# A change to a kernel

A Trainium2 kernel in raw Bass. Each change is traced through the code before it is run; then its result is given, and at the end why.

## The inputs

The reference program's inputs, by name, type and shape:

~~~text
L0_attn_x: float32 [8, 256, 128]
L0_attn_W_in: float32 [256, 128]
L0_attn_W_conv: float32 [128, 1, 4]
L0_attn_b_conv: float32 [128]
L0_attn_W_xproj: float32 [32, 128]
L0_attn_W_dt: float32 [128, 128]
L0_attn_b_dt: float32 [128]
L0_attn_A_log: float32 [128, 16]
L0_attn_ln_gamma: float32 [128]
L0_attn_ln_beta: float32 [128]
L0_attn_W_out: float32 [128, 128]
L0_attn_b_out: float32 [128]
L0_ffn_gate_w: float32 [8, 128]
L0_ffn_gate_up_w: float32 [8, 1024, 128]
L0_ffn_down_w: float32 [8, 128, 512]
~~~

## The kernel

This version passes the check below. Parts that the changes do not touch are left out, as marked.

~~~python
from contextlib import ExitStack
import concourse.bass as bass
from concourse import mybir
ALU = mybir.AluOpType
ACT = mybir.ActivationFunctionType
AX = mybir.AxisListType
F32 = mybir.dt.float32
F32R = mybir.dt.float32r
BF16 = mybir.dt.bfloat16
I32 = mybir.dt.int32
I16 = mybir.dt.int16
U32 = mybir.dt.uint32
P = 128
B, L, D = 8, 256, 128
T = B * L
C = T // P
GROUPS, GC = 4, C // 4
GT = GC * P
E, F, TOPK = 8, 512, 2
FC = F // P
J = TOPK * C
NT = (T * TOPK - E) // P + E
RING = 3
HEAD = 5
LOOPS = (NT - 1 - HEAD) // RING
GU = 2 * F
WCOLS = GU + FC * D
N = 16
TAPS = 4
PAD = TAPS
BLEN = L + PAD
EPS = 1e-5
BC_PARTS = 3
BCR = BC_PARTS * 2 * N
IN_BANK, Z_BANK, DECAY_BANK = 2, 4, 4
DT_BANK, BC_BANK = (6, 6, 6, 0), (7, 7, 7, 1)
Y_BANK = (0, 1, 7, 6)
TURN_BANK = (0, 0, 0)
LOGITS_BANK = (2, 2, 2, 4)
ARRIVALS = 4
DVE_EXPERTS = (2, 3)
POOL_EXPERTS = tuple(e for e in range(E) if e not in DVE_EXPERTS)
ACT_GROUPS = 2
DVE_DELTAS = 3
SPARE_BANK = 5
LAG = 4
K_IOTA, K_TRI, K_CENTRE, K_IDENT = 0, P, 2 * P, 3 * P
K_TILE = 4 * P
K_BLOCK = K_TILE + C
K_P = K_BLOCK + J
K_SEL = K_P + 1
K_COLS = K_SEL + 2 * N
V_BCONV, V_BDT, V_GAMMA, V_BETA, V_CONV = 0, 1, 2, 3, 4
V_ALOG = V_CONV + TAPS
V_COLS = V_ALOG + N
M_INX, M_INZ, M_DT, M_OUT, M_BOUT, M_BC = 0, D, 2 * D, 3 * D, 4 * D, 5 * D
M_GATE = M_BC + BCR
M_COLS = M_GATE + E
assert GU == 2 * FC * D
assert HEAD + LOOPS * RING == NT - 1
def past(value):
    return not isinstance(value, int) or value > 0
def tile_steps(engine, step):
    for i in range(1, HEAD):
        step(i, i % RING)
    with engine.Fori(0, LOOPS) as m:
        for u in range(RING):
            step(m * RING + (HEAD + u), (HEAD + u) % RING)
    step(NT - 1, (NT - 1) % RING)
def macaron_block(nc, x_in, experts_in, consts_in, vectors_in, mats_in, out):
    with ExitStack() as ctx:
        def sb(name, shape, dt=F32):
            return ctx.enter_context(nc.sbuf_tensor(name, shape, dt))
        def sem(name):
            return ctx.enter_context(nc.semaphore(name))
        xn_dram = [nc.dram_tensor(f"xn_rows_{l}", (T, D), F32).ap() for l in range(2)]
        y_dram = [nc.dram_tensor(f"expert_rows_{l}", (TOPK * T, D), F32).ap() for l in range(2)]
        ps = ctx.enter_context(nc.psum_tensor("ps", [P, 8, 512], F32))
        consts = sb("consts", [P, K_COLS])
        vectors = sb("vectors", [P, V_COLS])
        mats = sb("mats", [P, M_COLS])
        ident = consts[:, K_IDENT:K_IDENT + P]
        tri_b = sb("tri_b", [P, P], BF16)
        ones_b = sb("ones_b", [P, P], BF16)
# ... lines 85 to 129 left out
        JP = J // GROUPS
# ... lines 131 to 161 left out
        delta = xn[:].rearrange("p c d -> p (c d)")
        hc = shared[:, 0:4 * GT].rearrange("p (r t) -> p r t", r=4)
        silu = shared[:, 4 * GT:6 * GT].rearrange("p (r t) -> p r t", r=2)
        soft = shared[:, 0:4 * GT]
# ... lines 166 to 181 left out
        xn_turned, xnT_ready = sem("xn_turned"), sem("xnT_ready")
        xn_stored = [sem(f"xn_stored_{g}") for g in range(GROUPS)]
        logits_ready, ldiff_ready, e2_ready = sem("logits_ready"), sem("ldiff_ready"), sem("e2_ready")
        picked_ready, prefix_ready = sem("picked_ready"), sem("prefix_ready")
        onehot_ready, onehot_used = sem("onehot_ready"), sem("onehot_used")
        ids_ready, index_ready = sem("ids_ready"), sem("index_ready")
        gathered = [sem(f"gathered_{r}") for r in range(RING)]
        scattered = [sem(f"scattered_{r}") for r in range(RING)]
        x_turned, xT_hi_done, xT_ready = sem("x_turned"), sem("xT_hi_done"), sem("xT_ready")
        gate_done, gelu_done = sem("gate_done"), sem("gelu_done")
        up_done, hact_done = sem("up_done"), sem("hact_done")
        h_turned, hT_hi_done, hT_ready = sem("h_turned"), sem("hT_hi_done"), sem("hT_ready")
        down_done, ya_done, y_ready = sem("down_done"), sem("ya_done"), sem("y_ready")
        y_loaded = [sem(f"y_loaded_{g}") for g in range(GROUPS)]
        y_scaled = [sem("y_scaled_by_act"), sem("y_scaled_by_pool")]
        x_moved = sem("x_moved")
        xz_done, silu_done, gate_ready = sem("xz_done"), sem("silu_done"), sem("gate_ready")
        proj_done, abs_done, exp_done, log_done = sem("proj_done"), sem("abs_done"), sem("exp_done"), sem("log_done")
        pos_done = sem("pos_done")
        dg_ready, bc_hi_done, bc_rest_done, bc_mid_done, bc_ready = (
            sem("dg_ready"), sem("bc_hi_done"), sem("bc_rest_done"), sem("bc_mid_done"), sem("bc_ready"))
        cb_added, decay_padded, delta_ready = sem("cb_added"), sem("decay_padded"), sem("delta_ready")
        pool_delta_ready, pool_dg_ready = sem("pool_delta_ready"), sem("pool_dg_ready")
        b_spread, c_spread, c_copied, decay_ready = sem("b_spread"), sem("c_spread"), sem("c_copied"), sem("decay_ready")
        bx_ready, h_ready, hc_ready, hc_summed = sem("bx_ready"), sem("h_ready"), sem("hc_ready"), sem("hc_summed")
        yT_ready, y_turned, out_done, out_added = sem("yT_ready"), sem("y_turned"), sem("out_done"), sem("out_added")
        out_scaled_s = sem("out_scaled")
        yvar_ready, yrstd_ready = sem("yvar_ready"), sem("yrstd_ready")
        stored = sem("stored")
        def spread(ap, axis, shape):
            return ap.unsqueeze(axis).to_broadcast(shape)
        def batch_pair(q):
            return xnT[:, 2 * q:2 * q + 2, PAD:BLEN]
        def grp(g):
            return slice(g * GC, (g + 1) * GC)
        def wait_normalised(engine, s, g):
            if s == 2 and g >= ACT_GROUPS:
                engine.wait_ge(xn_last_ready, g - ACT_GROUPS + 1)
            else:
                engine.wait_ge(xn_ready, s * GROUPS + g + 1)
        def w_rest(engine, e, done):
            engine.wait_ge(w_hi_done, e + 1)
            come = arrival[e % ARRIVALS]
            engine.tensor_tensor(w_lo[:, e, :], come[:, 0:GU], w_hi[:, e, :].bitcast(F32), ALU.subtract)
            engine.tensor_tensor(w_down[:, e, :, 1, :], come[:, GU:WCOLS].rearrange("p (f d) -> p f d", f=FC),
                                 w_down[:, e, :, 0, :].bitcast(F32), ALU.subtract).then_inc(done, 1)
        block = ctx.enter_context(nc.Block())
        @block.sync
        def _(sp):
            for g in range(GROUPS):
                sp.dma_start(x[:, grp(g), :], x_in[:, grp(g), :]).then_inc(x_loaded[g], 16)
                if g == 0:
                    sp.dma_start(consts[:], consts_in).then_inc(consts_in_s, 16)
            sp.dma_start(mats[:], mats_in).then_inc(mats_in_s, 16)
            sp.dma_start(vectors[:], vectors_in).then_inc(vectors_in_s, 16)
            for e in range(ARRIVALS):
                sp.dma_start(arrival[e], experts_in[:, e, :]).then_inc(w_loaded[e], 16)
            for l in range(2):
                rows = xn_dram[l].rearrange("(c p) d -> p c d", p=P)
                y_rows = y_dram[l].rearrange("(k c p) d -> p k c d", k=TOPK, p=P)
                for g in range(GROUPS):
                    wait_normalised(sp, 2 * l, g)
                    sp.dma_start(rows[:, grp(g), :], xn[:, grp(g), :]).then_inc(xn_stored[g], 16)
                if l == 0:
                    for e in range(ARRIVALS, E):
                        before = e - ARRIVALS
                        sp.wait_ge(w_hi_done, before + 1)
                        if before in DVE_EXPERTS:
                            sp.wait_ge(w_lo_by_dve, DVE_EXPERTS.index(before) + 1)
                        else:
                            sp.wait_ge(w_lo_by_pool, POOL_EXPERTS.index(before) + 1)
                        sp.dma_start(arrival[e % ARRIVALS], experts_in[:, e, :]).then_inc(w_loaded[e % ARRIVALS], 16)
# ... lines 254 to 263 left out
        def _(pool):
            order = [0]
            def chain(ins):
                order[0] += 1
                ins.then_inc(pool_order, 1)
                pool.wait_ge(pool_order, order[0])
# ... lines 270 to 274 left out
            def rsqrt(s, g):
                v = grp(g)
                pool.wait_ge(var_ready, s * GROUPS + g + 1)
                pool.tensor_tensor(rstd[:, v], var_e[:, v], neg_half[:, v], ALU.pow).then_inc(rstd_ready, 1)
            def rsqrt_y(g):
                v = grp(g)
                pool.wait_ge(yvar_ready, g + 1)
                pool.tensor_tensor(yrstd[:, v], var_y[:, v], neg_half[:, v], ALU.pow).then_inc(yrstd_ready, 1)
            def ffn(l):
                t0 = l * NT
                def get(t):
                    r = t % RING
                    if t >= RING:
                        pool.wait_ge(x_turned, t0 + t - RING + 1)
                    pool.indirect_dma_start(
                        out=xg[:, r, :], out_offset=None, in_=xn_dram[l],
                        in_offset=bass.IndirectOffsetOnAxis(ap=get_i[:, t:t + 1].bitcast(U32), axis=0),
                        bounds_check=T - 1, oob_is_err=False).then_inc(gathered[r], 16)
                def put(t):
                    pool.wait_ge(y_ready, t0 + t + 1)
                    pool.indirect_dma_start(
                        out=y_dram[l], in_=ysb[:, t % RING, :], in_offset=None,
                        out_offset=bass.IndirectOffsetOnAxis(ap=put_i[:, t:t + 1].bitcast(U32), axis=0),
                        bounds_check=TOPK * T - 1, oob_is_err=False).then_inc(scattered[t % RING], 16)
                pool.wait_ge(index_ready, l + 1)
                for g in range(GROUPS):
# ... lines 301 to 310 left out
            def scale_experts(l, g):
                pool.wait_ge(y_loaded[g], 16 * TOPK * (l + 1))
                pool.tensor_tensor(ybuf[g][:, 1], ybuf[g][:, 1],
                                   spread(half_w[:, 1, grp(g)], 2, [P, GC, D]), ALU.mult).then_inc(y_scaled[1], 1)
            def mamba():
# ... lines 316 to 336 left out
                def step(k, n, ring_new):
                    pool.wait_ge(h_ready, k + 1)
                    pool.wait_ge(c_copied, k + 1)
                    if not ring_new:
                        pool.wait_ge(hc_summed, k - 3)
                    pool.tensor_tensor(hc[:, n % 4, :], hs[:, n % 4, :], c_row[:, n % 4, :],
                                       ALU.mult).then_inc(hc_ready, 1)
                for n in range(N):
                    step(n, n, n < 4)
                with pool.Fori(1, GROUPS) as q:
                    for n in range(N):
                        step(q * N + n, n, False)
            for g in range(GROUPS):
                rsqrt(0, g)
# ... lines 351 to 362 left out
        def _(act):
            def copy_turned(s, g):
                act.wait_ge(xn_turned, s * GROUPS + g + 1)
                nc.scalar.copy(batch_pair(g), ps[:, TURN_BANK[s] + g % 2, :].rearrange("p (b t) -> p b t", b=2)
                               ).then_inc(xnT_ready, 1)
            order = [0]
            def normalise(g):
                act.wait_ge(shift_ready, g + 1)
                act.wait_ge(xn_stored[g], 16)
                for c in range(g * GC, (g + 1) * GC):
                    i = nc.scalar.activation(xn[:, c, :], x[:, c, :], ACT.Identity, bias=shift[:, c:c + 1],
                                             scale=rstd[:, c:c + 1])
                i.then_inc(xn_ready, 1)
            def scale_output(q):
                act.wait_ge(yrstd_ready, q + 1)
                act.wait_ge(out_done, q + 1)
                for c in range(GC):
                    i = nc.scalar.activation(out_scaled[:, q, c * P:(c + 1) * P], ps[:, 2 + q, c * P:(c + 1) * P],
                                             ACT.Copy, scale=yrstd[:, q * GC + c:q * GC + c + 1])
                i.then_inc(out_scaled_s, 1)
            def scale_experts(l, g):
                act.wait_ge(y_loaded[g], 16 * TOPK * (l + 1))
                for c in range(GC):
                    i = nc.scalar.activation(ybuf[g][:, 0, c, :], ybuf[g][:, 0, c, :], ACT.Copy,
                                             scale=half_w[:, 0, g * GC + c:g * GC + c + 1])
                i.then_inc(y_scaled[0], 1)
            def load_table(function, i):
                nc.scalar.activation(table_use[:, i:i + 1], consts[:, 0:1], function)
            def split_weights(e):
                act.wait_ge(w_loaded[e % ARRIVALS], 16 * (e // ARRIVALS + 1))
                come = arrival[e % ARRIVALS]
                nc.scalar.copy(w_hi[:, e, :], come[:, 0:GU])
                nc.scalar.copy(w_down[:, e, :, 0, :], come[:, GU:WCOLS].rearrange("p (f d) -> p f d", f=FC)
                               ).then_inc(w_hi_done, 1)
# ... lines 397 to 401 left out
                def x_hi(t, r):
                    act.wait_ge(x_turned, t0 + t + 1)
                    if past(t0 + t - RING + 1):
                        act.wait_ge(up_done, t0 + t - RING + 1)
                    nc.scalar.copy(xT_hi[:, r, :], ps[:, 0, 0:P]).then_inc(xT_hi_done, 1)
                def act_gelu(t):
                    act.wait_ge(gate_done, t0 + t + 1)
                    if past(t0 + t):
                        act.wait_ge(hact_done, 2 * (t0 + t))
                    nc.scalar.activation(gelu, ps[:, 1, :], ACT.Gelu).then_inc(gelu_done, 1)
                def h_hi(t, r):
                    act.wait_ge(h_turned, t0 + t + 1)
                    if past(t0 + t - RING + 1):
                        act.wait_ge(down_done, t0 + t - RING + 1)
                    nc.scalar.copy(hT_hi[:, r, :], ps[:, 3, :]).then_inc(hT_hi_done, 1)
                def y_first(t):
                    act.wait_ge(down_done, t0 + t + 1)
                    if past(t0 + t):
                        act.wait_ge(y_ready, t0 + t)
                    nc.scalar.copy(ya[:], ps[:, 4, 0:D]).then_inc(ya_done, 1)
                def step(i, r):
                    if not (isinstance(i, int) and i == NT - 1):
                        x_hi(i + 1, (r + 1) % RING)
                    h_hi(i - 1, (r - 1) % RING)
                    act_gelu(i)
                    if not (isinstance(i, int) and i == 1):
                        y_first(i - 2)
# ... lines 429 to 435 left out
            def mamba():
                def input_silu(q):
                    act.wait_ge(xz_done, q + 1)
                    if q >= 2:
                        act.wait_ge(gate_ready, q - 1)
                    nc.scalar.activation(silu[:, q % 2, :], ps[:, IN_BANK + q % 2, :], ACT.Silu,
                                         bias=vectors[:, V_BCONV:V_BCONV + 1]).then_inc(silu_done, 1)
                def split_bc(q):
                    cols = slice(q * GT, (q + 1) * GT)
                    act.wait_ge(proj_done, q + 1)
                    if q < GROUPS - 1:
                        nc.scalar.copy(bc[0:BCR, cols], ps[0:BCR, BC_BANK[q], :]).then_inc(bc_hi_done, 1)
                    nc.scalar.activation(soft[:, cols], ps[:, DT_BANK[q], :], ACT.Abs,
                                         bias=vectors[:, V_BDT:V_BDT + 1]).then_inc(abs_done, 1)
                    if q < GROUPS - 1:
                        act.wait_ge(bc_rest_done, q + 1)
                        nc.scalar.copy(bc[0:2 * 2 * N, cols], bc_rest).then_inc(bc_mid_done, 1)
                def exp_minus(cols, groups):
                    act.wait_ge(abs_done, groups)
                    nc.scalar.activation(soft[:, cols], soft[:, cols], ACT.Exp, scale=-1.0).then_inc(exp_done, 1)
# ... lines 456 to 476 left out
                def decay(q, n):
                    from_delta = delta[:, bass.ds(q * GT, GT)].rearrange("p (b t) -> p b t", b=2)[:, :, 1:L]
                    to = ps[:, DECAY_BANK + n % 2, :].rearrange("p (b t) -> p b t", b=2)[:, :, 1:L]
                    nc.scalar.activation(to, from_delta, ACT.Exp, scale=neg_a[:, n:n + 1]).then_inc(decay_ready, 1)
                def copy_c(k, n, first, ring_new):
                    act.wait_ge(c_spread, k + 1)
                    if not ring_new:
                        act.wait_ge(hc_ready, k - 3)
                    if not first:
                        act.wait_ge(h_ready, k)
                    nc.scalar.copy(c_row[:, n % 4, :], ps[:, 2 + n % 2, :]).then_inc(c_copied, 1)
                act.wait_ge(decay_padded, 1)
                act.wait_ge(delta_ready, 1)
# ... lines 490 to 496 left out
                with act.Fori(1, GROUPS - 1) as q:
                    for n in range(N):
                        copy_c(q * N + n, n, False, False)
                        decay(q + (n + 1) // N, (n + 1) % N)
                for n in range(N):
                    copy_c((GROUPS - 1) * N + n, n, False, False)
                    if n + 1 < N:
                        decay(GROUPS - 1, n + 1)
# ... lines 505 to 532 left out
        def _(pe):
            def keep_clock(n, bank=SPARE_BANK):
                for _ in range(n):
                    pe.matmul(ps[:, bank, :], ones_b[:], spread(ones_b[:], 1, [P, F // P, P]), start=True, stop=True)
            def turn_group(s, g):
                wait_normalised(pe, s, g)
                if g >= 2:
                    pe.wait_ge(xnT_ready, s * GROUPS + g - 1)
                for c in range(GC):
                    t = pe.transpose(ps[:, TURN_BANK[s] + g % 2, c * P:(c + 1) * P], xn[:, g * GC + c, :], ident)
                t.then_inc(xn_turned, 1)
            gu_hi, gu_lo = (w[:].rearrange("p e w -> p (e w)") for w in (w_hi, w_lo))
            dn_hi_lo = w_down[:].rearrange("p e f s d -> p (e f s d)")
            def split_product(acc, x_hi, x_lo, w_cols):
                pe.matmul(acc, x_hi, gu_hi[:, w_cols], start=True, stop=False)
                pe.matmul(acc, x_hi, gu_lo[:, w_cols], start=False, stop=False)
                return pe.matmul(acc, x_lo, gu_hi[:, w_cols], start=False, stop=True)
            def logits(l, g):
                pe.wait_ge(xnT_ready, 2 * l * GROUPS + g + 1)
                for c in range(GC):
                    at = 2 * g + c // 2, PAD + (c % 2) * P
                    m = pe.matmul(ps[:, LOGITS_BANK[g], (g * GC + c) * E:(g * GC + c + 1) * E],
                                  xnT[:, at[0], at[1]:at[1] + P], mats[:, M_GATE:M_GATE + E],
                                  start=True, stop=True)
                m.then_inc(logits_ready, 1)
            def route(l):
                pe.wait_ge(picked_ready, l + 1)
                flat = picked[:].rearrange("p c e -> p (c e)")
                w = (C + 1) * E
                pe.matmul(ps[:, 3, 0:w], tri_b[:], flat, start=True, stop=False)
                for s in range(1, C + 1):
                    m = pe.matmul(ps[:, 3, s * E:w], ones_b[:], flat[:, 0:w - s * E], start=False, stop=(s == C))
                m.then_inc(prefix_ready, 1)
                for g in range(GROUPS):
# ... lines 567 to 572 left out
            def ffn(l):
                t0 = l * NT
                def turn_x(t, r, n):
                    pe.wait_ge(gathered[r], (l * (NT // RING) + n + 1) * 16)
                    if past(t0 + t):
                        pe.wait_ge(xT_ready, t0 + t)
                    pe.transpose(ps[:, 0, 0:P], xg[:, r, :], ident).then_inc(x_turned, 1)
                def gate_p(t, r):
                    pe.wait_ge(xT_ready, t0 + t + 1)
                    if past(t0 + t):
                        pe.wait_ge(gelu_done, t0 + t)
                    split_product(ps[:, 1, :], xT_hi[:, r, :], xT_lo[:, r, :],
                                  bass.ds(weights_at(r), F)).then_inc(gate_done, 1)
                def up_p(t, r):
                    if past(t0 + t):
                        pe.wait_ge(hact_done, 2 * (t0 + t))
                    split_product(ps[:, 2, :], xT_hi[:, r, :], xT_lo[:, r, :],
                                  bass.ds(weights_at(r) + F, F)).then_inc(up_done, 1)
                def turn_h(t):
                    if past(t0 + t):
                        pe.wait_ge(hT_ready, t0 + t)
                    for f in range(FC):
                        if f % 2 == 0:
                            pe.wait_ge(hact_done, 2 * (t0 + t) + f // 2 + 1)
                        m = pe.transpose(ps[:, 3, f * P:(f + 1) * P], hact[:, f * P:(f + 1) * P], ident)
                    m.then_inc(h_turned, 1)
                def down_p(t, r):
                    pe.wait_ge(hT_ready, t0 + t + 1)
                    if past(t0 + t):
                        pe.wait_ge(y_ready, t0 + t)
                    for f in range(FC):
                        w = weights_at(r) + 2 * f * D
                        pe.matmul(ps[:, 4, 0:2 * D], hT_hi[:, r, f * P:(f + 1) * P], dn_hi_lo[:, bass.ds(w, 2 * D)],
                                  start=(f == 0), stop=False, skip_group_check=True)
                        m = pe.matmul(ps[:, 4, 0:D], hT_lo[:, r, f * P:(f + 1) * P], dn_hi_lo[:, bass.ds(w, D)],
                                      start=False, stop=(f == FC - 1), skip_group_check=True)
                    m.then_inc(down_done, 1)
                def read_expert(t, r):
                    pe.reg_load(weights_reg[r], weights_i[0:1, bass.ds(t, 1)])
                def weights_at(r):
                    return pe.snap(weights_reg[r], min_val=0, max_val=(E - 1) * GU)
                pe.wait_ge(index_ready, l + 1)
                pe.wait_ge(w_lo_by_dve, len(DVE_EXPERTS))
                pe.wait_ge(w_lo_by_pool, len(POOL_EXPERTS))
                keep_clock(8)
                read_expert(0, 0)
                read_expert(1, 1)
# ... lines 620 to 623 left out
                def step(i, r):
                    after, before = (r + 1) % RING, (r + 1) % RING
                    if not (isinstance(i, int) and i == NT - 1):
                        n = (i + 1) // RING if isinstance(i, int) else turns_before(i, r)
                        turn_x(i + 1, after, n)
                    turn_h(i - 1)
                    gate_p(i, r)
                    up_p(i, r)
                    if not (isinstance(i, int) and i == 1):
                        down_p(i - 2, before)
                    if not (isinstance(i, int) and i == NT - 1):
                        read_expert(i + 1, after)
                def turns_before(i, r):
                    return loop_m[0] + (HEAD + (r - HEAD) % RING + 1) // RING
                loop_m = [None]
                for i in range(1, HEAD):
                    step(i, i % RING)
# ... lines 641 to 644 left out
                step(NT - 1, (NT - 1) % RING)
                turn_h(NT - 1)
                down_p(NT - 2, (NT - 2) % RING)
                down_p(NT - 1, (NT - 1) % RING)
            def mamba():
                def through_w_in(q):
                    if q >= 2:
                        pe.wait_ge(gate_ready, q - 1)
                    pe.wait_ge(xnT_ready, GROUPS + q + 1)
                    for k in range(TAPS):
                        start = PAD - TAPS + 1 + k
                        pe.matmul(ps[:, IN_BANK + q % 2, :], conv_w[:, k, :], xnT[:, 2 * q:2 * q + 2, start:start + L],
                                  start=(k == 0), stop=(k == TAPS - 1))
                    pe.matmul(ps[:, Z_BANK + q % 2, :], mats[:, M_INZ:M_INZ + D], batch_pair(q),
                              start=True, stop=True).then_inc(xz_done, 1)
                def through_w_dt(q):
                    cols = slice(q * GT, (q + 1) * GT)
                    pe.wait_ge(gate_ready, q + 1)
                    if 0 < q < GROUPS - 1:
                        pe.wait_ge(abs_done, q)
                        pe.wait_ge(pos_done, q)
                    pe.matmul(ps[0:BCR, BC_BANK[q], :], mats[:, M_BC:M_BC + BCR], gate[:, cols], start=True, stop=True)
                    pe.matmul(ps[:, DT_BANK[q], :], mats[:, M_DT:M_DT + D], gate[:, cols],
                              start=True, stop=True).then_inc(proj_done, 1)
                pe.wait_ge(x_moved, 1)
                keep_clock(7)
                for j in range(GROUPS + 2):
                    if 1 <= j < GROUPS + 1:
                        through_w_in(j - 1)
                    if j < GROUPS:
                        turn_group(1, j)
                    if j >= 2:
                        through_w_dt(j - 2)
                def spread_bc(q, n, first):
                    k = q * N + n
                    if not first:
                        pe.wait_ge(bx_ready, k - 1)
                    pe.matmul(ps[:, n % 2, :], sel_b[0:BCR, n:n + 1].to_broadcast([BCR, P]),
                              bc[0:BCR, bass.ds(q * GT, GT)], start=True, stop=True).then_inc(b_spread, 1)
                    if not first:
                        pe.wait_ge(c_copied, k - 1)
                    pe.matmul(ps[:, 2 + n % 2, :], sel_b[0:BCR, N + n:N + n + 1].to_broadcast([BCR, P]),
                              bc[0:BCR, bass.ds(q * GT, GT)], start=True, stop=True).then_inc(c_spread, 1)
                def sum_states(q, n, first):
                    k = q * N + n
                    pe.wait_ge(hc_ready, k + 1)
                    if n == 0 and not first:
                        pe.wait_ge(yT_ready, q)
                    pe.matmul(ps[:, 6, :], ident, hc[:, n % 4, :], start=(n == 0), stop=(n == N - 1)
                              ).then_inc(hc_summed, 1)
                pe.wait_ge(bc_ready, GROUPS)
                for n in range(LAG):
                    spread_bc(0, n, n < 2)
                keep_clock(9, BC_BANK[0])
                for n in range(N):
                    sum_states(0, n, True)
                    spread_bc((n + LAG) // N, (n + LAG) % N, False)
                with pe.Fori(1, GROUPS - 1) as q:
                    for n in range(N):
                        sum_states(q, n, False)
                        spread_bc(q + (n + LAG) // N, (n + LAG) % N, False)
                def y_rows(q):
                    pe.wait_ge(yT_ready, q + 1)
                    for c in range(GC):
                        m = pe.transpose(ps[:, Y_BANK[q], c * P:(c + 1) * P], y_chunk(q, c), ident)
                    m.then_inc(y_turned, 1)
                def through_w_out(q):
                    for c in range(GC):
                        m = pe.matmul(ps[:, 2 + q, c * P:(c + 1) * P], y_chunk(q, c), out_w[:], start=True, stop=True)
                    m.then_inc(out_done, 1)
                def y_chunk(q, c):
                    return xnT[:, 2 * q + c // 2, PAD + (c % 2) * P:PAD + (c % 2 + 1) * P]
                for n in range(N):
                    if n == N - 1:
                        pe.wait_ge(bx_ready, GROUPS * N)
                        for q in range(GROUPS - 1):
                            y_rows(q)
                        pe.wait_ge(c_copied, GROUPS * N)
                        through_w_out(0)
                        through_w_out(1)
                    sum_states(GROUPS - 1, n, False)
                    if n + LAG < N:
                        spread_bc(GROUPS - 1, n + LAG, False)
                pe.wait_ge(h_ready, GROUPS * N)
                through_w_out(2)
                y_rows(GROUPS - 1)
                through_w_out(3)
                for g in range(GROUPS + 1):
                    if g < GROUPS:
                        turn_group(2, g)
                    if g:
                        logits(1, g - 1)
            weights_reg = [pe.alloc_register(f"weights_{r}") for r in range(RING)]
            pe.wait_ge(consts_in_s, 16)
            pe.wait_ge(xnT_padded, 1)
            for g in range(GROUPS + 1):
                if g < GROUPS:
                    turn_group(0, g)
                if g:
                    pe.wait_ge(mats_in_s, 16)
                    logits(0, g - 1)
            pe.wait_ge(consts_ready, 1)
            for k in range(TAPS):
                m = pe.transpose(ps[:, 5, k * P:(k + 1) * P], conv_rows[:, k, :], ident)
            m.then_inc(setup_mm, 1)
            pe.matmul(ps[:, 6, 0:P], consts[:, K_CENTRE:K_CENTRE + P], out_g[:], start=True, stop=True).then_inc(setup_mm, 1)
            pe.matmul(ps[:, 7, 0:P], beta_b[:], mats[:, M_OUT:M_OUT + D], start=True, stop=True).then_inc(setup_mm, 1)
            route(0)
            ffn(0)
            mamba()
            route(1)
            ffn(1)
        @block.vector
        def _(dve):
            order = [0]
            def chain(ins):
                order[0] += 1
                ins.then_inc(dve_order, 1)
                dve.wait_ge(dve_order, order[0])
            def statistics(rows, g, ready_sem, var=var_e):
                for c in range(GC):
                    i = dve.bn_stats(stats[:, g * GC + c, :], rows(c))
                chain(i)
                for c in range(GC):
                    i = dve.bn_aggr(mv[:, g * GC + c, :], stats[:, g * GC + c, :])
                chain(i)
                dve.tensor_scalar(var[:, grp(g)], mv[:, grp(g), 1], EPS, None, ALU.add).then_inc(ready_sem, 1)
            def input_statistics(g):
                statistics(lambda c: x[:, g * GC + c, :], g, var_ready)
            def normalise(s, g):
                dve.wait_ge(rstd_ready, s * GROUPS + g + 1)
                if s:
                    dve.wait_ge(xn_stored[g], 16)
                for c in range(g * GC, (g + 1) * GC):
                    i = dve.tensor_scalar(xn[:, c, :], x[:, c, :], mv[:, c, 0:1], rstd[:, c:c + 1],
                                          ALU.subtract, ALU.mult)
                i.then_inc(xn_last_ready if s == 2 else xn_ready, 1)
            def mean_shift(g):
                dve.wait_ge(rstd_ready, 2 * GROUPS + g + 1)
                dve.scalar_tensor_tensor(out=shift[:, grp(g)], in0=mv[:, grp(g), 0], scalar=-1.0, in1=rstd[:, grp(g)],
                                         op0=ALU.mult, op1=ALU.mult).then_inc(shift_ready, 1)
            def route(l):
                for part in (slice(0, C - GC), slice(C - GC, C)):
# ... lines 788 to 801 left out
                    chain(dve.tensor_reduce(rank[:, part], beats[:, part], AX.X, ALU.add))
                dve.tensor_scalar(picked[:, 0:C, :], rank[:], 2.0, None, ALU.is_lt).then_inc(picked_ready, 1)
                dve.tensor_scalar(top[:, 0], rank[:], 0.0, None, ALU.is_equal)
                chain(dve.tensor_scalar(top[:, 1], rank[:], 1.0, None, ALU.is_equal))
                chain(dve.tensor_tensor(prod[:], top[:], spread(lg[:], 1, [P, TOPK, C, E]), ALU.mult))
                chain(dve.tensor_reduce(lsel[:], prod[:], AX.X, ALU.add))
# ... lines 808 to 818 left out
                chain(dve.tensor_tensor(prod[:], top[:], spread(slot[:], 1, [P, TOPK, C, E]), ALU.mult))
                with nc.allow_low_precision(reason="one term of the sum is not 0, and it is a whole number"):
                    chain(dve.tensor_reduce(slot_i[:].rearrange("p (k c) -> p k c", k=TOPK), prod[:], AX.X, ALU.add))
                dve.tensor_scalar(slot_row[:], slot_i[:], P - 1, None, ALU.bitwise_and)
                chain(dve.tensor_scalar(slot_tile[:], slot_i[:], -P, None, ALU.bitwise_and))
                def blocks(ap, n):
                    return spread(ap.rearrange("p (g j) -> p g j", j=JP), 2, [P, GROUPS, n, JP])
                chain(dve.tensor_tensor(in_tile[:], spread(tile_x[:], 1, [P, GROUPS, NT, JP]), blocks(slot_tile[:], NT),
                                        ALU.is_equal))
                dve.tensor_tensor(ids_rhs[:, 0], in_tile[:], blocks(block_b[:], NT), ALU.mult)
                dve.tensor_scalar(ids_rhs[:, 1], in_tile[:], consts[:, K_P:K_P + 1], None, ALU.mult)
                for g in range(GROUPS):
                    if l or g >= 2:
# ... lines 832 to 839 left out
                dve.wait_ge(e2_ready, l + 1)
                chain(dve.tensor_scalar(den[:], e2[:], 1.0, None, ALU.add))
                chain(dve.reciprocal(den[:], den[:]))
                dve.tensor_scalar(half_w[:, 0], den[:], 0.5, None, ALU.mult)
                chain(dve.tensor_tensor(half_w[:, 1], den[:], e2[:], ALU.mult))
                chain(dve.tensor_scalar(half_w[:, 1], half_w[:, 1], 0.5, None, ALU.mult))
                dve.wait_ge(onehot_used, (l + 1) * GROUPS)
                chain(dve.tensor_copy(ids[:], ps[:, 4, 0:NT]))
                chain(dve.scalar_tensor_tensor(out=put_f[:], in0=ids[:], scalar=float(P), in1=ps[:, 4, NT:2 * NT],
                                               op0=ALU.mult, op1=ALU.add))
                chain(dve.tensor_scalar(put_i[:], put_f[:], float((J + 1) * P), None, ALU.add))
                dve.tensor_scalar(get_i[:], put_i[:], T - 1, None, ALU.bitwise_and).then_inc(index_ready, 1)
            def ffn(l):
                t0 = l * NT
                def x_lo(t, r):
                    dve.wait_ge(xT_hi_done, t0 + t + 1)
                    if past(t0 + t - RING + 1):
                        dve.wait_ge(up_done, t0 + t - RING + 1)
                    dve.tensor_tensor(xT_lo[:, r, :], ps[:, 0, 0:P], xT_hi[:, r, :].bitcast(F32),
                                      ALU.subtract).then_inc(xT_ready, 1)
                def h_act(t):
                    dve.wait_ge(up_done, t0 + t + 1)
                    dve.wait_ge(gelu_done, t0 + t + 1)
                    if past(t0 + t):
                        dve.wait_ge(h_turned, t0 + t)
                    for half in (slice(0, F // 2), slice(F // 2, F)):
                        dve.tensor_tensor(hact[:, half], ps[:, 2, half], gelu[:, half], ALU.mult).then_inc(hact_done, 1)
                def h_lo(t, r):
                    dve.wait_ge(hT_hi_done, t0 + t + 1)
                    if past(t0 + t - RING + 1):
                        dve.wait_ge(down_done, t0 + t - RING + 1)
                    dve.tensor_tensor(hT_lo[:, r, :], ps[:, 3, :], hT_hi[:, r, :].bitcast(F32),
                                      ALU.subtract).then_inc(hT_ready, 1)
                def y_sum(t, r, n):
                    dve.wait_ge(ya_done, t0 + t + 1)
                    if past(l * (NT // RING) + n):
                        dve.wait_ge(scattered[r], (l * (NT // RING) + n) * 16)
                    dve.tensor_tensor(ysb[:, r, :], ps[:, 4, D:2 * D], ya[:], ALU.add).then_inc(y_ready, 1)
                def step(i, r, m=None):
                    if not (isinstance(i, int) and i == NT - 1):
                        x_lo(i + 1, (r + 1) % RING)
                    h_lo(i - 1, (r - 1) % RING)
                    h_act(i)
                    if not (isinstance(i, int) and i == 1):
                        n = (i - 2) // RING if m is None else m + (HEAD + (r - HEAD) % RING - 2) // RING
                        y_sum(i - 2, (r - 2) % RING, n)
                x_lo(0, 0)
# ... lines 887 to 897 left out
            def add_experts(l, g):
                for k in range(TOPK):
                    dve.wait_ge(y_scaled[k], l * GROUPS + g + 1)
                    i = dve.tensor_tensor(x[:, grp(g), :], x[:, grp(g), :], ybuf[g][:, k], ALU.add)
                    if k == 0:
                        chain(i)
                i.then_inc(x_moved, 1)
                dve.wait_ge(x_moved, l * GROUPS + g + 1)
            def mamba():
                def gate_product(q):
                    dve.wait_ge(silu_done, q + 1)
                    dve.tensor_tensor(gate[:, q * GT:(q + 1) * GT], ps[:, Z_BANK + q % 2, :], silu[:, q % 2, :],
                                      ALU.mult).then_inc(gate_ready, 1)
                def split_bc(q):
                    cols = slice(q * GT, (q + 1) * GT)
                    if q == GROUPS - 1:
                        dve.wait_ge(proj_done, q + 1)
                        chain(dve.tensor_copy(bc[0:BCR, cols], ps[0:BCR, BC_BANK[q], :]))
                    else:
                        dve.wait_ge(bc_hi_done, q + 1)
                    if q:
                        dve.wait_ge(bc_ready, q)
                    dve.tensor_tensor(bc_rest, ps[0:2 * 2 * N, BC_BANK[q], :], bc[0:2 * 2 * N, cols],
                                      ALU.subtract).then_inc(bc_rest_done, 1)
                    if q == GROUPS - 1:
# ... lines 923 to 926 left out
                                      ALU.add, ALU.max).then_inc(pos_done, 1)
                    if q < GROUPS - 1:
                        dve.wait_ge(bc_mid_done, q + 1)
                    dve.tensor_tensor(bc[0:2 * N, cols], bc_rest[0:2 * N, :], bc[0:2 * N, cols],
                                      ALU.subtract).then_inc(bc_ready, 1)
                for g in range(3):
                    add_experts(0, g)
                    if g == 1:
                        normalise(1, 0)
                    input_statistics(g)
                for j in range(GROUPS + 2):
                    if j + 1 < GROUPS:
                        normalise(1, j + 1)
                    if j + 3 < GROUPS:
                        add_experts(0, j + 3)
                        input_statistics(j + 3)
                    if 1 <= j < GROUPS + 1:
                        gate_product(j - 1)
                    if j == GROUPS:
                        dve.wait_ge(gate_ready, GROUPS)
                        for bank in range(2):
                            i = dve.memset(ps[:, DECAY_BANK + bank, 0:GT:L], 0.0)
                        i.then_inc(decay_padded, 1)
                    if j >= 2:
                        split_bc(j - 2)
                def add_delta(q):
                    cols = slice(q * GT, (q + 1) * GT)
                    dve.wait_ge(log_done, q + 1)
                    dve.tensor_tensor(delta[:, cols], delta[:, cols], soft[:, cols], ALU.add).then_inc(delta_ready, 1)
                def gate_delta(q):
                    cols = slice(q * GT, (q + 1) * GT)
                    dve.wait_ge(delta_ready, q + 1)
                    dve.tensor_tensor(gate[:, cols], gate[:, cols], delta[:, cols], ALU.mult).then_inc(dg_ready, 1)
                def y_add(q):
                    dve.wait_ge(hc_summed, (q + 1) * N)
                    at = xnT[:, bass.ds(q * 2, 2), PAD:BLEN]
                    dve.tensor_tensor(at, ps[:, 6, :].rearrange("p (b t) -> p b t", b=2), at,
                                      ALU.add).then_inc(yT_ready, 1)
                def b_times_input(q, n, ring_new=False):
                    dve.wait_ge(b_spread, q * N + n + 1)
                    if not ring_new:
                        dve.wait_ge(h_ready, q * N + n - 3)
                    dve.tensor_tensor(bx[n % 4], ps[:, n % 2, :], gate[:, bass.ds(q * GT, GT)],
                                      ALU.mult).then_inc(bx_ready, 1)
                def scan(q, n, first):
                    k = q * N + n
                    dve.wait_ge(bx_ready, k + 1)
                    dve.wait_ge(decay_ready, k + 1)
                    if not first:
                        dve.wait_ge(hc_ready, k - 3)
                    dve.tensor_tensor_scan(hs[:, n % 4, :], ps[:, DECAY_BANK + n % 2, :], bx[n % 4], 0.0,
                                           ALU.mult, ALU.add).then_inc(h_ready, 1)
                add_delta(0)
                gate_delta(0)
                dve.wait_ge(dg_ready, 1)
                b_times_input(0, 0, True)
                for n in range(N):
                    if n == N - 1:
                        dve.wait_ge(dg_ready, DVE_DELTAS)
                        dve.wait_ge(pool_dg_ready, GROUPS - DVE_DELTAS)
                    b_times_input((n + 1) // N, (n + 1) % N, n + 1 < 4)
                    scan(0, n, n < 4)
                    if n + 1 < DVE_DELTAS:
                        add_delta(n + 1)
                    if n % 4 == 3 and n // 4 + 1 < DVE_DELTAS:
                        gate_delta(n // 4 + 1)
                with dve.Fori(1, GROUPS - 1) as q:
                    for n in range(N):
                        b_times_input(q + (n + 1) // N, (n + 1) % N)
                        scan(q, n, False)
                        if n == 1:
                            y_add(q - 1)
                for n in range(N):
                    if n + 1 < N:
                        b_times_input(GROUPS - 1, n + 1)
                    scan(GROUPS - 1, n, False)
                    if n == 1:
                        y_add(GROUPS - 2)
                def y_statistics(q):
                    dve.wait_ge(y_turned, q + 1)
                    statistics(lambda c: ps[:, Y_BANK[q], c * P:(c + 1) * P], q, yvar_ready, var_y)
                def add_output(q):
                    dve.wait_ge(out_scaled_s, q + 1)
                    dve.tensor_tensor(x[:, grp(q), :].rearrange("p c d -> p (c d)"),
                                      x[:, grp(q), :].rearrange("p c d -> p (c d)"), out_scaled[:, q],
                                      ALU.add).then_inc(out_added, 1)
                    dve.wait_ge(out_added, q + 1)
                y_statistics(0)
                y_statistics(1)
                y_add(GROUPS - 1)
                y_statistics(2)
                y_statistics(3)
                dve.wait_ge(cb_added, 1)
                for q in range(GROUPS):
                    add_output(q)
                    input_statistics(q)
                    if 1 <= q <= ACT_GROUPS:
                        mean_shift(q - 1)
                for g in range(ACT_GROUPS, GROUPS):
                    normalise(2, g)
            dve.wait_ge(consts_in_s, 16)
            dve.tensor_copy(tri_b[:], consts[:, K_TRI:K_TRI + P])
            dve.tensor_copy(sel_b[:], consts[:, K_SEL:K_SEL + 2 * N])
            for g in range(GROUPS):
                dve.wait_ge(x_loaded[g], 16)
                input_statistics(g)
                if g:
                    normalise(0, g - 1)
            normalise(0, GROUPS - 1)
            dve.tensor_copy(iota_x[:], spread(consts[:, K_IOTA:K_IOTA + P], 2, [P, P, JP]))
            dve.tensor_scalar(tile_x[:], spread(consts[:, K_IOTA:K_IOTA + NT], 2, [P, NT, JP]), float(P), None, ALU.mult)
            dve.tensor_copy(block_b[:], consts[:, K_BLOCK:K_BLOCK + J])
            dve.wait_ge(mats_in_s, 16)
            dve.wait_ge(vectors_in_s, 16)
            dve.wait_ge(xnT_padded, 1)
            for k in range(TAPS):
                dve.tensor_scalar(conv_rows[:, k, :], mats[:, M_INX:M_INX + D], vectors[:, V_CONV + k:V_CONV + k + 1],
                                  None, ALU.mult)
            dve.tensor_scalar(out_g[:], mats[:, M_OUT:M_OUT + D], vectors[:, V_GAMMA:V_GAMMA + 1], None, ALU.mult)
            dve.tensor_copy(beta_b[:], vectors[:, V_BETA:V_BETA + 1].to_broadcast([P, P])).then_inc(consts_ready, 1)
            for e in DVE_EXPERTS:
# ... lines 1048 to 1057 left out
_INS = ["x_rows", "experts", "consts", "vectors", "mats"]
def _constants():
# ... lines 1060 to 1062 left out
    k[:, K_IOTA:K_IOTA + P] = i
    k[:, K_TRI:K_TRI + P] = i[:, None] < i[None, :]
    k[:, K_CENTRE:K_CENTRE + P] = np.eye(P) - 1.0 / P
    k[:, K_IDENT:K_IDENT + P] = np.eye(P)
    k[:, K_TILE:K_TILE + C] = P * np.arange(C)
    k[:, K_BLOCK:K_BLOCK + J] = np.arange(J) - (J + 1)
    k[:, K_P] = i
    k[:, K_SEL:K_SEL + 2 * N] = (i[:, None] % (2 * N)) == np.arange(2 * N)
    return k
def kernel(**inputs):
    import numpy as np
# ... lines 1074 to 1089 left out
    arrays = {k: np.ascontiguousarray(v) for k, v in arrays.items()}
    nc = bacc.Bacc("TRN2", target_bir_lowering=False, num_devices=1)
    args = [nc.dram_tensor(f"in_{k}", arrays[k].shape, mybir.dt.from_np(arrays[k].dtype), kind="ExternalInput").ap()
            for k in _INS]
    args.append(nc.dram_tensor("out_rows", (P, C, D), F32, kind="ExternalOutput").ap())
    macaron_block(nc, *args)
    r = run_bass_kernel_spmd(nc, [{f"in_{k}": arrays[k] for k in _INS}], core_ids=[0])
    return r.results[0]["out_rows"].transpose(1, 0, 2).reshape(B, L, D)
~~~

## The check

Each version is built for the chip and then run in the instruction-level simulator with its race detector on. The run must end, and the outputs must be finite and agree with the reference within bounds. A version can fail by a data race, a semaphore race, a deadlock, NaN or inf, wrong values, a read of memory that it has not written, or a refusal by the build. The simulator fills memory that was never written with NaN and refuses most reads of bytes that still belong to an earlier tile.

## Change 1, to the kernel above

~~~diff
--- before.py
+++ after.py
@@ -34,6 +34,7 @@
 BCR = BC_PARTS * 2 * N
 IN_BANK, Z_BANK, DECAY_BANK = 2, 4, 4
 DT_BANK, BC_BANK = (6, 6, 6, 0), (7, 7, 7, 1)
+Y_AFTER = 3
 Y_BANK = (0, 1, 7, 6)
 TURN_BANK = (0, 0, 0)
 LOGITS_BANK = (2, 2, 2, 4)
@@ -43,7 +44,7 @@
 ACT_GROUPS = 2
 DVE_DELTAS = 3
 SPARE_BANK = 5
-LAG = 4
+B_LAG, C_LAG = 5, 4
 K_IOTA, K_TRI, K_CENTRE, K_IDENT = 0, P, 2 * P, 3 * P
 K_TILE = 4 * P
 K_BLOCK = K_TILE + C
@@ -212,6 +213,10 @@
             return ap.unsqueeze(axis).to_broadcast(shape)
         def batch_pair(q):
             return xnT[:, 2 * q:2 * q + 2, PAD:BLEN]
+        def y_bank(q):
+            if isinstance(q, int):
+                return ps[:, 7 - q % 2, :]
+            return ps[:, bass.ds(q + 5, 1), :].rearrange("p o t -> p (o t)")
         def grp(g):
             return slice(g * GC, (g + 1) * GC)
         def wait_normalised(engine, s, g):
@@ -675,34 +680,38 @@
                         turn_group(1, j)
                     if j >= 2:
                         through_w_dt(j - 2)
-                def spread_bc(q, n, first):
-                    k = q * N + n
+                def spread_b(q, n, first=False):
                     if not first:
-                        pe.wait_ge(bx_ready, k - 1)
+                        pe.wait_ge(bx_ready, q * N + n - 1)
                     pe.matmul(ps[:, n % 2, :], sel_b[0:BCR, n:n + 1].to_broadcast([BCR, P]),
                               bc[0:BCR, bass.ds(q * GT, GT)], start=True, stop=True).then_inc(b_spread, 1)
+                def spread_c(q, n, first=False):
                     if not first:
-                        pe.wait_ge(c_copied, k - 1)
+                        pe.wait_ge(c_copied, q * N + n - 1)
                     pe.matmul(ps[:, 2 + n % 2, :], sel_b[0:BCR, N + n:N + n + 1].to_broadcast([BCR, P]),
                               bc[0:BCR, bass.ds(q * GT, GT)], start=True, stop=True).then_inc(c_spread, 1)
+                def spread_ahead(q, n):
+                    spread_b(q + (n + B_LAG) // N, (n + B_LAG) % N)
+                    spread_c(q + (n + C_LAG) // N, (n + C_LAG) % N)
                 def sum_states(q, n, first):
                     k = q * N + n
                     pe.wait_ge(hc_ready, k + 1)
                     if n == 0 and not first:
-                        pe.wait_ge(yT_ready, q)
-                    pe.matmul(ps[:, 6, :], ident, hc[:, n % 4, :], start=(n == 0), stop=(n == N - 1)
+                        pe.wait_ge(yT_ready, q - 1)
+                    pe.matmul(y_bank(q), ident, hc[:, n % 4, :], start=(n == 0), stop=(n == N - 1)
                               ).then_inc(hc_summed, 1)
                 pe.wait_ge(bc_ready, GROUPS)
-                for n in range(LAG):
-                    spread_bc(0, n, n < 2)
-                keep_clock(9, BC_BANK[0])
+                for n in range(B_LAG):
+                    spread_b(0, n, n < 2)
+                    if n < C_LAG:
+                        spread_c(0, n, n < 2)
                 for n in range(N):
                     sum_states(0, n, True)
-                    spread_bc((n + LAG) // N, (n + LAG) % N, False)
+                    spread_ahead(0, n)
                 with pe.Fori(1, GROUPS - 1) as q:
                     for n in range(N):
                         sum_states(q, n, False)
-                        spread_bc(q + (n + LAG) // N, (n + LAG) % N, False)
+                        spread_ahead(q, n)
                 def y_rows(q):
                     pe.wait_ge(yT_ready, q + 1)
                     for c in range(GC):
@@ -723,8 +732,10 @@
                         through_w_out(0)
                         through_w_out(1)
                     sum_states(GROUPS - 1, n, False)
-                    if n + LAG < N:
-                        spread_bc(GROUPS - 1, n + LAG, False)
+                    if n + B_LAG < N:
+                        spread_b(GROUPS - 1, n + B_LAG)
+                    if n + C_LAG < N:
+                        spread_c(GROUPS - 1, n + C_LAG)
                 pe.wait_ge(h_ready, GROUPS * N)
                 through_w_out(2)
                 y_rows(GROUPS - 1)
@@ -957,10 +968,10 @@
                     cols = slice(q * GT, (q + 1) * GT)
                     dve.wait_ge(delta_ready, q + 1)
                     dve.tensor_tensor(gate[:, cols], gate[:, cols], delta[:, cols], ALU.mult).then_inc(dg_ready, 1)
-                def y_add(q):
+                def y_add(q, bank=None):
                     dve.wait_ge(hc_summed, (q + 1) * N)
                     at = xnT[:, bass.ds(q * 2, 2), PAD:BLEN]
-                    dve.tensor_tensor(at, ps[:, 6, :].rearrange("p (b t) -> p b t", b=2), at,
+                    dve.tensor_tensor(at, (y_bank(q) if bank is None else bank).rearrange("p (b t) -> p b t", b=2), at,
                                       ALU.add).then_inc(yT_ready, 1)
                 def b_times_input(q, n, ring_new=False):
                     dve.wait_ge(b_spread, q * N + n + 1)
@@ -994,13 +1005,13 @@
                     for n in range(N):
                         b_times_input(q + (n + 1) // N, (n + 1) % N)
                         scan(q, n, False)
-                        if n == 1:
-                            y_add(q - 1)
+                        if n == Y_AFTER:
+                            y_add(q - 1, ps[:, bass.ds(8 - q, 1), :].rearrange("p o t -> p (o t)"))
                 for n in range(N):
                     if n + 1 < N:
                         b_times_input(GROUPS - 1, n + 1)
                     scan(GROUPS - 1, n, False)
-                    if n == 1:
+                    if n == Y_AFTER:
                         y_add(GROUPS - 2)
                 def y_statistics(q):
                     dve.wait_ge(y_turned, q + 1)
~~~

### Trace

1. The hunks in order.
- `Y_AFTER = 3`: a new constant, used by the DVE loops.
- `LAG = 4` becomes `B_LAG, C_LAG = 5, 4`.
- New helper `y_bank(q)`: for an int it is `ps[:, 7 - q % 2, :]`, otherwise a run-time bank `q + 5`.
- PE: `spread_bc` is split into `spread_b` (banks 0/1, `bx_ready`, `b_spread`) and `spread_c` (banks 2/3, `c_copied`, `c_spread`), and `spread_ahead` is added.
- PE `sum_states`: the output moves from bank 6 to `y_bank(q)`, and the wait goes from `yT_ready >= q` to `q - 1`.
- PE prologue: five B and four C spreads. `keep_clock(9, BC_BANK[0])` is removed.
- PE last group: separate bounds for B and C.
- DVE `y_add`: reads `y_bank(q)` or a passed bank. In the loop it runs at `n == 3` with bank `8 - q`; after the loop it runs at `n == 3` as well.

2. Do PE and DVE agree on the bank?
- PE: `sum_states(0, ...)` is an int call, bank 7. In `pe.Fori(1, GROUPS - 1)` the trips are q=1 and q=2, and `q + 5` gives 6 and 7. The last group, q=3, is an int call, 7 - 1 = 6. The sequence is 7, 6, 7, 6.
- DVE: loop trip q=1 does `y_add(0, bank 8 - 1 = 7)` and q=2 does `y_add(1, bank 6)`. Then `y_add(GROUPS - 2)` is y_add(2), bank 7, and `y_add(GROUPS - 1)` is bank 6.
- All four match. Both run-time indices stay in 6..7, inside the 8 banks. The view of `[P, 1, 512]` merged to `[P, 512]` is one bank, which is the limit for one matmul output.

3. Is the weaker wait `pe.wait_ge(yT_ready, q - 1)` enough?
- q=1 waits for 0, which always holds. Bank 6 has no earlier y sum in it.
- q=2 waits for 1: y_add(0) has read bank 7.
- q=3 waits for 2: y_add(1) has read bank 6.
- Each wait covers the last reader of the bank being restarted. While PE sums into one bank, DVE reads the other, so no bank is shared between two engines. `start=(n == 0)` clears only that bank's bits, so the other bank's sum survives.

4. Are banks 7 and 6 free of earlier users when the first sums start?
- Bank 7 held `BC_BANK` for q=0..2. Its readers are ACT's `nc.scalar.copy(bc[0:BCR, cols], ...)`, which signals `bc_hi_done`, and DVE's `bc_rest` subtract. DVE waits `bc_hi_done`, and its `bc_ready` increment comes after the subtract. PE has `pe.wait_ge(bc_ready, GROUPS)` before any spread, which covers both readers.
- Bank 6 held `DT_BANK` for q=0..2. ACT's Abs precedes the `bc_mid_done` copy on ACT's FIFO queue, and DVE waits `bc_mid_done` before `bc_ready` in those groups. The `pos_done` instruction precedes `bc_ready` on DVE; the start of that instruction is left out.
- Bank 6 is now first written at q=1, later than sum 0, so this order holds with slack.
- The removed `keep_clock` was a write to bank 7 with no semaphore and no later reader, so no wait went with it.

5. Prologue of PE. Order: b0, c0, b1, c1, b2 (bx_ready 1), c2 (c_copied 1), b3 (bx_ready 2), c3 (c_copied 2), b4 (bx_ready 3).
- Can bx_ready reach 3 before any sum? DVE does bx(0), bx(1), scan(0), add_delta(1), bx(2). `ring_new` removes the `h_ready` wait for n < 4. scan(0) needs bx_ready 1 and decay_ready 1, and has no `hc_ready` wait. add_delta(1) needs log_done 2 from ACT; those lines are left out, but b4 directly before sum 0 introduces no dependence of ACT on PE's sums in the printed lines.
- `copy_c(1)` needs c_spread 2 and h_ready 1, both met. Nothing up to bx(2) waits on `hc_summed`.
- b4 overwrites bank 0, last read by bx(2), and bx_ready 3 is exactly that read.

6. Steady trip, global index k: sum(k) waits hc_ready k+1, then spread_b(k+5) waits bx_ready k+4, then spread_c(k+4) waits c_copied k+3.
- spread_b(k+5) replaces the bank read by bx(k+3); bx_ready k+4 means bx(k+3) is done. Is this a cycle? bx(k+3) needs b_spread k+4, that is spread_b(k+3), issued two trips earlier, and h_ready k. In DVE order it follows scan(k+1), which needs decay_ready k+2 and hc_ready k-2.
- decay(k+1) follows copy_c(k) on ACT: c_spread k+1 is already issued, hc_ready k-3 and h_ready k are earlier. The chain ends in earlier work.
- spread_c(k+4) needs copy_c(k+2): c_spread k+3 was issued at trip k-2, and h_ready k+2 needs scan(k+1). It closes the same way.
- Pool: hc(k+1) waits hc_summed k-2, already past. No cycle.

7. Does the later `y_add` block with the longer lead? At q=1, n=3: DVE has done bx up to 20 and scan(19), then waits hc_summed 16.
- bx(20) needs b_spread 21, issued at k=15 after sum(15), waiting bx_ready 19, which is bx(18). DVE issues bx(18) before that, so it is available.
- scan(19) needs hc_ready 16, i.e. hc(15): h_ready 16, c_copied 16, hc_summed 12. All come earlier.
- decay(19) follows copy_c(18): c_spread 19 was issued at trip k=14.
- sum(16) waits for yT_ready 0, so PE is not held either. At q=2, bx(36) needs spread_b(36) at k=31, before sum(32)'s yT wait is relevant; yT_ready 1 was given in trip q=1. At q=3, sum(48) needs yT_ready 2, given at q=2, n=3. There is no deadlock here.

8. Counts at the group seams. In the loop, n=11..15 give `(n + 5)//16 = 1` and n' = 0..4, so group 3 gets B spreads 0..4 from trip q=2. The last group's `n + B_LAG < N` runs n=0..10, giving 5..15. C: n=12..15 give 0..3, then 4..15. Each is 64 in total, in order, so `b_spread` and `c_spread` counts match their waits.

9. The end. At n=15 of group 3, PE waits bx_ready 64, then `y_rows(0)`, `(1)`, `(2)` write banks 0, 1, 7. Bank 7 is written after `yT_ready >= 3`, and y_add(2) read bank 7 at n=3. bx(63) is not held by sum(63): it precedes scan(63) and waits for b_spread 64, from spread_b at n=10, and h_ready 60. `y_rows(3)` writes bank 6 after yT_ready 4. Banks 2 and 3 for `through_w_out` follow c_copied 64, unchanged.
- DVE's `y_statistics(0)` and `(1)` come before y_add(3). They need y_turned 1 and 2, given before sum(63). Fine.

10. Legality of new operands. The matmul output is in PSUM, fp32, 512 columns, one bank at a run-time offset. The DVE add has a single PSUM input; `at` is SBUF. The Trainium skill allows one PSUM tensor input for VectorE and names no bar on a register-held output bank for a matmul. Whether the builder accepts `8 - q` on a loop variable and a run-time PSUM output is not settled by printed lines; run-time `bass.ds` slices of SBUF and arithmetic on q are already used.

11. Weighing. No race, wrong bank or cycle was found. The riskiest new access is `sum_states` restarting bank 7 at q=2 while y_add(0) may still read it; `pe.wait_ge(yT_ready, q - 1)` with value 1 closes it. The remaining doubt is builder acceptance of the run-time bank. The forecast is a pass.

Verdict before the run: it passes the check (chance of passing: 82 in 100).

### Result

The version passed the check.

## Why change 1 passed

A near version failed with a data race:

~~~text
PsumBankConflict: PSUM bank conflict (core 0): Activation WRITE(ps) and the earlier DVE READ(ps) both use PSUM bank 5, partitions 0-31, and nothing orders them: the earlier instruction is DVE instruction #458 and engine Activation is only synchronized with DVE instructions through #457.
Prior Instruction I-4631 : DVE TensorTensor out=[dt.float32@xnT_set:R[DVE_tmp_4650][[2080, 128], [260, 2], [1, 256]]] in=[dt.float32@ps_set:R[DVE_tmp_4638][[4096, 128], [1, 512]], dt.float32@xnT_set:R[DVE_tmp_4650][[2080, 128], [260, 2], [1, 256]]] op=AluOpType.add  update:S[yT_ready]++1
[cut]
~~~

From that version to this one:

~~~diff
--- before.py
+++ after.py
@@ -969,8 +969,8 @@
                     dve.wait_ge(delta_ready, q + 1)
                     dve.tensor_tensor(gate[:, cols], gate[:, cols], delta[:, cols], ALU.mult).then_inc(dg_ready, 1)
-                def y_add(q):
+                def y_add(q, bank=None):
                     dve.wait_ge(hc_summed, (q + 1) * N)
                     at = xnT[:, bass.ds(q * 2, 2), PAD:BLEN]
-                    dve.tensor_tensor(at, y_bank(q).rearrange("p (b t) -> p b t", b=2), at,
+                    dve.tensor_tensor(at, (y_bank(q) if bank is None else bank).rearrange("p (b t) -> p b t", b=2), at,
                                       ALU.add).then_inc(yT_ready, 1)
                 def b_times_input(q, n, ring_new=False):
@@ -1007,5 +1007,5 @@
                         scan(q, n, False)
                         if n == Y_AFTER:
-                            y_add(q - 1)
+                            y_add(q - 1, ps[:, bass.ds(8 - q, 1), :].rearrange("p o t -> p (o t)"))
                 for n in range(N):
                     if n + 1 < N:
~~~

The weakest place was the bank that `y_add` reads inside DVE's Fori. `y_bank` answers an int q with `7 - q % 2` and anything else with `q + 5`. On PE the loop's q is 1 and 2, so `q + 5` gives 6 and 7, and the four sums go to banks 7, 6, 7, 6.

DVE's loop adds the group before, `q - 1`, which is still a run-time value. The near version's `y_add(q - 1)` therefore evaluated to `(q - 1) + 5`: bank 5 at q=1 and bank 6 at q=2. Group 0's sum is in bank 7. Bank 5 is one of the `DECAY_BANK + n % 2` banks that ACT's `decay` writes, and nothing orders that write after the `y_add` read. The message names this pair: Activation WRITE and a DVE READ on PSUM bank 5, in a TensorTensor add that updates `yT_ready`.

The passing line hands in `ps[:, bass.ds(8 - q, 1), :]`, which is 7 and then 6. The code alone fixes these bank numbers; the unordered-access rule is the message's, and the Trainium skill's PSUM page likewise forbids two engines on one bank and quadrant at once.

Reuse of banks 6 and 7 is kept by `pe.wait_ge(yT_ready, q - 1)`.

The trace in hindsight. The forecast was right. Step 2 decided it: it evaluated both loops and got banks 7, 6, 7, 6 on both engines, closing the fault of the near version. Step 11 ranked the bank-7 restart as riskiest instead; its wait does close that access.

Step 6's "hc(k+1) waits hc_summed k-2" is true: the code's `pool.wait_ge(hc_summed, k - 3)`, taken at k+1, gives k-2, and step 7's 12 for hc(15) comes from the same line. The absence of a cycle stands.

Step 4 (start of the `pos_done` instruction) and step 5 (ACT's `log_done`) touched left-out lines. The pass settles, for the builder and simulator, step 10's doubt about `8 - q` and a run-time PSUM output bank; the chip was not run.

To carry over. When a helper picks a PSUM bank by one formula for ints and another for loop values, evaluate it at every argument passed, such as `q - 1` in a loop, and compare writer and reader banks trip by trip.
